# A change to a kernel

A Trainium2 kernel in Tile for eight cores. Each change is traced through the code before it is run; then its result is given, and at the end why.

## The inputs

From the reference program:

~~~python
kernel_name = 'mk_decoder_preln_d1_seqx_r8_a9c4f9'
~~~

The reference program's inputs, by name, type and shape, before any split over the cores:

~~~text
x: bfloat16 [32, 100, 256]
ctx_512: bfloat16 [32, 1444, 64]
L0_attn_Wq: bfloat16 [256, 256]
L0_attn_bq: bfloat16 [256]
L0_attn_Wk: bfloat16 [256, 256]
L0_attn_bk: bfloat16 [256]
L0_attn_Wv: bfloat16 [256, 256]
L0_attn_bv: bfloat16 [256]
L0_attn_Wg: bfloat16 [256, 256]
L0_attn_bg: bfloat16 [256]
L0_attn_Wo: bfloat16 [256, 256]
L0_attn_bo: bfloat16 [256]
L0_attn_gn_w: bfloat16 [256]
L0_attn_gn_b: bfloat16 [256]
L0_attn_decay: bfloat16 [16]
L0_xattn_Wq: bfloat16 [2048, 256]
L0_xattn_w_kc_q: bfloat16 [16, 128, 192]
L0_xattn_w_kc_kv: bfloat16 [16, 128, 64]
L0_xattn_W_qr: bfloat16 [16, 192, 64]
L0_xattn_W_kr: bfloat16 [16, 64, 64]
L0_xattn_Wo: bfloat16 [256, 2048]
L0_ffn_w1: bfloat16 [704, 256]
L0_ffn_w2: bfloat16 [704, 256]
L0_ffn_w3: bfloat16 [256, 704]
~~~

## The kernel

This version passes the check below.

~~~python
import numpy as np
import ml_dtypes
import concourse.bass as bass
import concourse.tile as tile
from concourse import mybir
BF = mybir.dt.bfloat16
F32 = mybir.dt.float32
ALU = mybir.AluOpType
AF = mybir.ActivationFunctionType
AX = mybir.AxisListType
N_CORES = 8
B, S, E, H, HD = 4, 100, 256, 16, 16
K, DQ, R, DC, L = 128, 192, 64, 64, 1444
FH, FC, FP = 704, 6, 88
LT, LMAIN, LTAIL = 12, 11, 36
PM, P1, P2, P3, PS, PW = 0, 256, 432, 608, 800, 808
NCH = 14
LN_EPS = 1e-5
FFN_EPS = 1e-8
Z_LO, Z_HI = 1e-20, 1e20
def input_shard_spec():
    ax = ("core_a", "core_b", "hbm")
    return {
        "x": (ax, None, None),
        "ctx_512": (ax, None, None),
        "L0_xattn_Wo": (None, ax),
        "L0_xattn_w_kc_kv": (ax, None, None),
        "L0_ffn_w1": (ax, None),
        "L0_ffn_w2": (ax, None),
        "L0_ffn_w3": (ax, None),
    }
def _rope_tables(length, dim):
    inv = (1.0 / 10000.0 ** (np.arange(0, dim, 2, dtype=np.float32) / np.float32(dim))).astype(np.float32)
    f = np.arange(length, dtype=np.float32)[:, None] * inv[None, :]
    return np.repeat(np.sin(f), 2, axis=-1), np.repeat(np.cos(f), 2, axis=-1)
def _bf(a):
    return np.ascontiguousarray(a).astype(ml_dtypes.bfloat16)
def _constants():
    c = {}
    d = np.arange(S)[None, :] - np.arange(S)[:, None]
    dm = np.zeros((128, 2 * S), np.float32)
    dm[:S] = np.stack([np.maximum(d, 0), (d >= 0).astype(np.float32)], 1).reshape(S, 2 * S)
    c["c1"] = _bf(np.concatenate([np.eye(128, dtype=np.float32), dm], 1))
    sin, cos = _rope_tables(S, DQ)
    q = 3 * (np.arange(128)[:, None] % 64) + np.arange(6)[None, :] % 3
    far = (q + 96) % DQ
    cq = cos[:, q]
    sq = np.where((q < 96)[None], sin[:, far], -sin[:, far])
    qt = np.stack([cq, sq], 0).transpose(2, 0, 3, 1)
    sin, cos = _rope_tables(L, DC)
    sg = np.concatenate([-sin[:, :32], sin[:, 32:]], -1)
    kt = np.zeros((128, 2, LT, DC), np.float32)
    for n, t in enumerate((cos, sg)):
        kt[:, n, :LMAIN] = t[: 128 * LMAIN].reshape(128, LMAIN, DC)
        kt[:LTAIL, n, LMAIN] = t[128 * LMAIN:]
    c["c2"] = _bf(np.concatenate([qt.reshape(128, -1), kt.reshape(128, -1)], 1))
    return c
def kernel(tc, ins, outs):
    nc = tc.nc
    V, G, A, T, SY = nc.vector, nc.gpsimd, nc.scalar, nc.tensor, nc.sync
    out = outs[0]
    consts = {k: nc.inline_tensor(v, name="tab_" + k) for k, v in _constants().items()}
    import contextlib
    st = contextlib.ExitStack()
    with st:
        wp = st.enter_context(tc.sbuf_pool(name="wp", bufs=1))
        wk = st.enter_context(tc.sbuf_pool(name="wk", bufs=2))
        w1p = st.enter_context(tc.sbuf_pool(name="w1p", bufs=1))
        ms = st.enter_context(tc.psum_pool(name="ms", bufs=3))
        sc = st.enter_context(tc.psum_pool(name="sc", bufs=2))
        avp = st.enter_context(tc.psum_pool(name="avp", bufs=1))
        main = contextlib.ExitStack()
        main.enter_context(tc.block(schedule_with_timeline_sim=True))
        rot = [0]
        spread = [True]
        def psum(shape, dt=F32):
            n = int(np.prod(shape[1:]))
            rot[0] += 1
            if spread[0] and rot[0] % 2:
                t = sc.tile([128, 1024 if dt == F32 else 2048], dt, name="s", tag="s")
            else:
                t = ms.tile([128, 512 if dt == F32 else 1024], dt, name="mt", tag="mt")
            ap = t[0:shape[0], 0:n]
            if len(shape) == 3:
                ap = ap.rearrange("p (a b) -> p a b", a=shape[1])
            return ap
        def nat(key, t, sl):
            SY.dma_start(out=t[sl] if sl is not None else t[:], in_=ins["L0_attn_" + key][:, :].rearrange("(k p) n -> p k n", p=128))
        xt = wp.tile([S, B, E], BF, name="xt")
        SY.dma_start(out=xt[:, 0, :], in_=ins["x"][0])
        c1 = wp.tile([128, 128 + 2 * S], BF, name="c1")
        A.dma_start(out=c1[:], in_=consts["c1"][:, :])
        wqn = wp.tile([128, 2, E], BF, name="wqn")
        wkn = wp.tile([128, 2, E], BF, name="wkn")
        brow = wp.tile([128, 7, E], BF, name="brow")
        dec = wp.tile([S, H], BF, name="dec")
        wvg = wp.tile([128, 2, 2 * E], BF, name="wvg")
        nat("Wq", wqn, None)
        A.dma_start(out=wkn[:], in_=ins["L0_attn_Wk"][:, :].rearrange("(k p) n -> p k n", p=128))
        A.dma_start(out=dec[:], in_=ins["L0_attn_decay"][None, :].to_broadcast([S, H]))
        def bias(eng, n):
            key = ("bq", "bk", "bv", "bg", "bo", "gn_w", "gn_b")[n]
            eng.dma_start(out=brow[:, n, :], in_=ins["L0_attn_" + key][None, :].to_broadcast([128, E]))
        bias(A, 0)
        bias(A, 1)
        nat("Wv", wvg, (slice(None), slice(None), slice(0, E)))
        nat("Wg", wvg, (slice(None), slice(None), slice(E, 2 * E)))
        bias(SY, 2)
        bias(SY, 3)
        SY.dma_start(out=xt[:, 1, :], in_=ins["x"][1])
        wkq = wp.tile([128, 8, 2, DQ], BF, name="wkq", tag="t6")
        wxq = wp.tile([128, 8, 2, E], BF, name="wxq", tag="t8")
        wkqv = ins["L0_xattn_w_kc_q"][:, :, :].rearrange("(g t) (p s) q -> (t p) g (s q)", t=2, s=2)
        wxqv = ins["L0_xattn_Wq"][:, :].rearrange("(g p s) n -> p g (s n)", g=8, s=2)
        for hh in range(2):
            SY.dma_start(out=wkq[:, 4 * hh:4 * hh + 4].rearrange("p g s n -> p g (s n)"), in_=wkqv[:, 4 * hh:4 * hh + 4])
            SY.dma_start(out=wxq[:, 4 * hh:4 * hh + 4].rearrange("p g s n -> p g (s n)"), in_=wxqv[:, 4 * hh:4 * hh + 4])
            bias(SY, 4 + hh)
        bias(SY, 6)
        won = wp.tile([128, 2, E], BF, name="won")
        nat("Wo", won, None)
        wqc = wp.tile([128, 8, 3, 64], BF, name="wqc")
        SY.dma_start(out=wqc[:].rearrange("p g t r -> p g (t r)"), in_=ins["L0_xattn_W_qr"][:, :, :].rearrange("(g t) (p s) r -> (t p) g (s r)", t=2, s=3))
        mhalf = wp.tile([128, H], F32, name="mhalf")
        G.memset(mhalf[:], -0.5)
        warm = wp.tile([128, 1], F32, name="warm")
        A.activation(out=warm[:], in_=mhalf[:, 0:1], func=AF.Exp)
        mean1 = wp.tile([128, S], BF, name="mean1")
        G.memset(mean1[:], 1.0 / 128)
        ctn = wp.tile([128, B, LT, DC], BF, name="ctn")
        G.memset(ctn[:, :, LMAIN, :], 0.0)
        c2 = wp.tile([128, 12 * S + 2 * LT * DC], BF, name="c2")
        SY.dma_start(out=c2[:], in_=consts["c2"][:, :])
        SY.dma_start(out=ctn[:, 0:1, 0:LMAIN, :], in_=ins["ctx_512"][0:1, 0:128 * LMAIN, :].rearrange("b (p c) d -> p b c d", p=128))
        SY.dma_start(out=ctn[0:LTAIL, :, LMAIN, :], in_=ins["ctx_512"][:, 128 * LMAIN:, :].rearrange("b p d -> p b d"))
        wqb = wp.tile([128, 2, 8, 3, 128], BF, name="wqb")
        for t in range(2):
            o = 64 * t
            SY.dma_start(out=wqb[o:o + 64, 0, :, :, o:o + 64].rearrange("p g s r -> p (g s) r"), in_=wqc[o:o + 64].rearrange("p g s r -> p (g s) r"))
        for t in range(2):
            o = 64 * t
            for hf in range(2):
                d0, s0 = o + 32 * hf, o + 32 * (1 - hf)
                SY.dma_start(out=wqb[d0:d0 + 32, 1, :, :, o:o + 64].rearrange("p g s r -> p (g s) r"), in_=wqc[s0:s0 + 32].rearrange("p g s r -> p (g s) r"))
        wkrn = wp.tile([128, 8, 128], BF, name="wkrn")
        G.memset(wkrn[:].bitcast(F32), 0.0)
        wkr = ins["L0_xattn_W_kr"][:, :, :].rearrange("(p t) d r -> t d p r", t=2)
        SY.dma_start(out=wkrn[0:64, :, 0:64], in_=wkr[0])
        SY.dma_start(out=wkrn[64:128, :, 64:128], in_=wkr[1])
        SY.dma_start(out=ctn[:, 1:, 0:LMAIN, :], in_=ins["ctx_512"][1:, 0:128 * LMAIN, :].rearrange("b (p c) d -> p b c d", p=128))
        SY.dma_start(out=xt[:, 2:, :], in_=ins["x"][2:].rearrange("b s e -> s b e"))
        wxo = wp.tile([128, 2, 256], BF, name="wxo")
        SY.dma_start(out=wxo[:], in_=ins["L0_xattn_Wo"][:, :].rearrange("(k p) n -> p k n", p=128))
        wkv = wp.tile([128, 2, DC], BF, name="wkv")
        SY.dma_start(out=wkv[:], in_=ins["L0_xattn_w_kc_kv"][:, :, :].rearrange("h k d -> k h d"))
        w12n = wp.tile([FP, 2, E], BF, name="w12n")
        SY.dma_start(out=w12n[:, 0, :], in_=ins["L0_ffn_w1"][:, :])
        SY.dma_start(out=w12n[:, 1, :], in_=ins["L0_ffn_w2"][:, :])
        w3n = wp.tile([32, FH], BF, name="w3n")
        SY.dma_start(out=w3n[:], in_=ins["L0_ffn_w3"][:, :])
        ident = c1[:, 0:128]
        dtab = c1[0:S, 128:128 + 2 * S].rearrange("p (a b) -> p a b", a=2)
        qtab = c2[:, 0:12 * S].rearrange("p (u c s) -> p u c s", u=2, c=6)
        ktab = c2[:, 12 * S:].rearrange("p (u c d) -> p u c d", u=2, c=LT)
        onesf = wp.tile([128, 128], F32, name="onesf")
        x1 = wp.tile([S, B, E], F32, name="x1")
        v1 = [wp.tile([S, H, HD + 1], BF, name="v1_%d" % b) for b in range(B)]
        G.memset(v1[0][:, :, HD:], 1.0)
        qz = [wp.tile([128, 2, 8, S], BF, name="qz%d" % b) for b in range(B)]
        wpad = wp.tile([128, 2, 2, 16, 32], BF, name="wpad")
        bpad = wp.tile([128, 2, 16, 32], BF, name="bpad", tag="t2")
        bcol = wp.tile([128, 8], F32, name="bcol")
        dmat = wp.tile([S, H, S], BF, name="dmat")
        darg = wp.tile([S, H, S], F32, name="darg", tag="t10")
        V.memset(wpad[:, :, :, :, 16:32].bitcast(F32), 0.0)
        G.memset(bpad[:, :, :, 16:32].bitcast(F32), 0.0)
        def prep_r(n=0):
            V.tensor_scalar(out=wpad[:, n, :, :, 0:16], in0=(wqn, wkn)[n][:].rearrange("p k (h d) -> p k h d", d=16),
                            scalar1=0.25 if n == 0 else 1.0, scalar2=None, op0=ALU.mult)
        def prep_b():
            for n in range(2):
                V.tensor_scalar(out=bpad[:, n, :, 0:16], in0=brow[:, n, :].rearrange("p (h d) -> p h d", d=16),
                                scalar1=0.25 if n == 0 else 1.0, scalar2=None, op0=ALU.mult)
        def prep_c():
            bt = psum([128, 8, 128], BF)
            for n in range(2):
                for c in range(4):
                    T.transpose(bt[:, n * 4 + c, :], bpad[:, n, 4 * c:4 * c + 4, :].rearrange("p h d -> p (h d)"), ident)
            V.tensor_copy(out=bcol[:], in_=bt[:, :, 0])
        decv = dec[:].rearrange("p (c i) -> p i c", c=4)
        def prep_d(i):
            (V if i < 2 else G).tensor_tensor(out=darg[:, 4 * i:4 * i + 4], in0=dtab[:, 0:1, :].to_broadcast([S, 4, S]),
                                              in1=decv[:, i, :].unsqueeze(2).to_broadcast([S, 4, S]), op=ALU.mult)
        def prep_x(n):
            h = slice(8 * n, 8 * n + 8)
            A.activation(out=dmat[:, h], in_=darg[:, h], func=AF.Exp)
        def prep_e(n):
            h = slice(8 * n, 8 * n + 8)
            (G if n else V).tensor_tensor(out=dmat[:, h], in0=dmat[:, h], in1=dtab[:, 1:2, :].to_broadcast([S, 8, S]), op=ALU.mult)
        def evac(eng, out, in_):
            if eng is A:
                A.copy(out=out, in_=in_)
            else:
                eng.tensor_copy(out=out, in_=in_)
        def layernorm(src, dst, kind, mid=None, newton=False):
            stt = wk.tile([S, 6], F32, name="st6" + kind)
            V.bn_stats(out=stt[:], in_=src)
            mv = wk.tile([S, 2], F32, name="mv" + kind)
            V.bn_aggr(out=mv[:], in_=stt[:])
            rs = wk.tile([S, 3], F32, name="rs" + kind)
            V.tensor_scalar(out=rs[:, 0:1], in0=mv[:, 1:2], scalar1=LN_EPS, scalar2=None, op0=ALU.add)
            if newton:
                rsqrt(rs[:, 1:2], rs[:, 0:1], rs[:, 2:3])
            else:
                G.tensor_tensor(out=rs[:, 1:2], in0=rs[:, 0:1], in1=mhalf[0:S, 0:1], op=ALU.pow)
            if mid is not None:
                mid()
            yield 2
            V.tensor_scalar(out=dst, in0=src, scalar1=mv[:, 0:1], scalar2=rs[:, 1:2], op0=ALU.subtract, op1=ALU.mult)
            yield 2
        def keep_warm(w, n):
            p = psum([128, 512])
            for _ in range(n):
                T.matmul(p[0:w.shape[1], :], w, wvg[:, 0, :], start=True, stop=True)
        def transpose_tok(src, dst, eng):
            p = psum([128, 2, S], BF)
            for k in range(2):
                T.transpose(p[:, k, :], src[:, k * 128:(k + 1) * 128], ident[0:S, 0:S])
            evac(eng, dst[:], p)
        wa = wp.tile([128, 2, 8, 3, 128], BF, name="wa", tag="t12")
        def prep_a():
            for g in range(8):
                ps = [psum([128, 2, DQ]) for _ in range(2)]
                for s_ in range(2):
                    for k in range(2):
                        for t in range(2):
                            T.matmul(ps[t][:, k, :], wxq[64 * t:64 * t + 64, g, s_, k * 128:(k + 1) * 128],
                                     wkq[64 * t:64 * t + 64, g, s_, :], start=(s_ == 0 and k == 0), stop=(s_ == 1), skip_group_check=True)
                for t in range(2):
                    A.copy(out=wa[:, :, g, :, 64 * t:64 * t + 64], in_=ps[t].rearrange("p k (q s) -> p k s q", s=3))
                yield 1
        def rsqrt(y, v, tmp):
            I32 = mybir.dt.int32
            V.tensor_scalar(out=tmp.bitcast(I32), in0=v.bitcast(I32), scalar1=1, scalar2=None, op0=ALU.logical_shift_right)
            V.tensor_scalar(out=y.bitcast(I32), in0=tmp.bitcast(I32), scalar1=-1, scalar2=0x5f3759df, op0=ALU.mult, op1=ALU.add)
            for _ in range(2):
                V.tensor_tensor(out=tmp, in0=y, in1=y, op=ALU.mult)
                V.scalar_tensor_tensor(out=tmp, in0=tmp, scalar=-0.5, in1=v, op0=ALU.mult, op1=ALU.mult)
                V.scalar_tensor_tensor(out=y, in0=tmp, scalar=1.5, in1=y, op0=ALU.add, op1=ALU.mult)
        wkrT = wp.tile([128, 8, 128], BF, name="wkrT")
        def prep_z():
            G.memset(wqb[0:64, :, :, :, 64:128].bitcast(F32), 0.0)
            G.memset(wqb[64:128, :, :, :, 0:64].bitcast(F32), 0.0)
        def prep_w():
            p = psum([128, 8, 128], BF)
            for i in range(8):
                T.transpose(p[:, i, :], wkrn[:, i, :], ident)
            V.tensor_copy(out=wkrT[:], in_=p)
        gat = wp.tile([128, 8, PW], BF, name="gat")
        tqt = wp.tile([128, 2 * 2 * 768 + 6 * E], BF, name="tq", tag="t10")
        tq12 = tqt[:, 0:3072].rearrange("p (w k f) -> p w k f", w=2, k=2)
        tq3 = tqt[:, 3072:].rearrange("p (c e) -> p c e", c=6)
        pay = wp.tile([128, PW], BF, name="pay")
        def prep_pay():
            psf = pay[:, PS:PS + 6].bitcast(F32)
            V.tensor_reduce(out=psf[0:FP, 0:2], in_=w12n[:], axis=AX.X, op=ALU.add, apply_absolute_value=True)
            V.tensor_reduce(out=psf[0:32, 2:3], in_=w3n[:], axis=AX.X, op=ALU.add, apply_absolute_value=True)
        def prep_shared():
            p = psum([128, 2, E], BF)
            for t in range(2):
                for k in range(2):
                    T.transpose(p[:, t, k * 128:(k + 1) * 128], wxo[:, k, t * 128:(t + 1) * 128], ident)
            woT = wp.tile([128, 2, E], BF, name="woT")
            V.tensor_copy(out=woT[:], in_=p)
            yield 1
            p = psum([128, E])
            for t in range(2):
                T.matmul(p[64 * t:64 * t + 64, :], wkv[:, t, :], woT[:, t, :], start=True, stop=True)
            V.tensor_copy(out=pay[:, PM:PM + E], in_=p)
            yield 1
            p = psum([128, 4, FP], BF)
            for n in range(2):
                for k in range(2):
                    T.transpose(p[:, 2 * n + k, :], w12n[:, n, k * 128:(k + 1) * 128], ident[0:FP, 0:FP])
            V.tensor_copy(out=pay[:, P1:P1 + 4 * FP], in_=p.rearrange("p a b -> p (a b)"))
            yield 1
            p = psum([128, 6, 32], BF)
            for c in range(6):
                w = min(128, FH - 128 * c)
                T.transpose(p[0:w, c, :], w3n[:, 128 * c:128 * c + w], ident[0:32, 0:32])
            p3 = pay[:, P3:P3 + 192].rearrange("p (c e) -> p c e", c=6)
            V.tensor_copy(out=p3[:, 0:5, :], in_=p[:, 0:5, :])
            V.tensor_copy(out=p3[0:64, 5, :], in_=p[0:64, 5, :])
            G.memset(onesf[:], 1.0)
            G.memset(tq12[:, :, :, FH:], 0.0)
            with tc.collective(replica_groups=[list(range(8))], shared_outs=[gat[:]], sems=1) as cc:
                cc.remote_dma_broadcast_einops(gat[:].bitcast(mybir.dt.int32), pay[:].bitcast(mybir.dt.int32), remote_sem=cc.sems[0], repeat="R p f -> S p R f")
                cc.wait_inc(cc.sems[0], 16, acquire=[gat[:]])
            yield 1
        def prep_ffn():
            gs = wp.tile([128, 3], F32, name="gs")
            V.tensor_reduce(out=gs[:], in_=gat[:, :, PS:PS + 6].bitcast(F32).rearrange("p r n -> p n r"), axis=AX.X, op=ALU.add)
            p = psum([128, 3])
            yield 1
            T.matmul(p, onesf[:], gs[:], start=True, stop=True)
            thr = wp.tile([128, 2, 3], F32, name="thr")
            V.tensor_scalar(out=thr[:, 0, :], in0=p, scalar1=1.0 / (FH * E), scalar2=FFN_EPS, op0=ALU.mult, op1=ALU.add)
            V.tensor_scalar(out=thr[:, 1, :], in0=thr[:, 0, :], scalar1=-0.5, scalar2=None, op0=ALU.mult)
            V.tensor_scalar(out=thr[:, 0, :], in0=thr[:, 0, :], scalar1=0.5, scalar2=None, op0=ALU.mult)
            for n in range(3):
                if n < 2:
                    src = gat[:, :, P1 + 176 * n:P1 + 176 * n + 176].rearrange("p r (k f) -> p k r f", k=2)
                    dst = tq12[:, n, :, 0:FH].rearrange("p k (r f) -> p k r f", r=8)
                else:
                    src = gat[:, :, P3:P3 + 192].rearrange("p r (c e) -> p c r e", c=6)
                    dst = tq3.rearrange("p c (r e) -> p c r e", r=8)
                for i in range(src.shape[1]):
                    V.tensor_scalar(out=dst[:, i], in0=src[:, i], scalar1=thr[:, 0, n:n + 1], scalar2=None, op0=ALU.is_gt)
                    if i % 2:
                        V.tensor_scalar(out=src[:, i], in0=src[:, i], scalar1=thr[:, 1, n:n + 1], scalar2=None, op0=ALU.is_lt)
                        G.tensor_tensor(out=dst[:, i], in0=src[:, i], in1=dst[:, i], op=ALU.subtract)
                    else:
                        V.scalar_tensor_tensor(out=dst[:, i], in0=src[:, i], scalar=thr[:, 1, n:n + 1], in1=dst[:, i], op0=ALU.is_lt, op1=ALU.subtract)
                    yield 1
        def retention(b, eng, mid=None):
            pre = b < 2
            xn = wk.tile([S, E], BF, name="xnr")
            yield from layernorm(xt[:, b, :], xn[:], "r", mid)
            xnT = wk.tile([128, 2, S], BF, name="xnTr")
            transpose_tok(xn, xnT, V)
            yield 2
            qk = wk.tile([128, 2, 4, S], BF, name="qk")
            pq = [psum([128, 4, S]) for t in range(2)]
            for t in range(2):
                for c in range(4):
                    for k in range(2):
                        T.matmul(pq[t][:, c, :], wpad[:, t, k, 4 * c:4 * c + 4, :].rearrange("p h d -> p (h d)"), xnT[:, k, :],
                                 start=(c == 0 and k == 0), stop=(k == 1 and b > 0), skip_group_check=True)
            if b == 0:
                for t in range(2):
                    for c in range(4):
                        T.matmul(pq[t][:, c, :], bpad[:, t, 4 * c:4 * c + 4, :].rearrange("p h d -> p (h d)"), mean1[:],
                                 start=False, stop=True, skip_group_check=True)
                V.tensor_copy(out=qk[:, 0], in_=pq[0])
                A.copy(out=qk[:, 1], in_=pq[1])
            else:
                for t in range(2):
                    V.tensor_tensor(out=qk[:, t], in0=pq[t], in1=bcol[:, t * 4:t * 4 + 4].unsqueeze(2).to_broadcast([128, 4, S]), op=ALU.add)
            yield 2
            rd = wk.tile([S, H, S], BF, name="rd")
            def scores(i):
                pr = psum([S, 4, S])
                for c in range(4):
                    T.matmul(pr[:, c, :], qk[32 * i:32 * i + 32, 1, c, :], qk[32 * i:32 * i + 32, 0, c, :], start=True, stop=True)
                return pr
            def decayed(i, pr):
                V.tensor_tensor(out=rd[:, 4 * i:4 * i + 4, :], in0=pr, in1=dmat[:, 4 * i:4 * i + 4, :], op=ALU.mult)
            prs = [scores(0), scores(1)]
            if b == 0:
                prep_e(0)
            decayed(0, prs[0])
            decayed(1, prs[1])
            yield 1
            p = psum([S, 2, E])
            for k in range(2):
                T.matmul(p.rearrange("p a b -> p (a b)"), xnT[:, k, :], wvg[:, k, :], start=(k == 0), stop=(k == 1))
            z = wk.tile([S, E], F32, name="z")
            V.tensor_tensor(out=z[:], in0=p[:, 1, :], in1=brow[0:S, 3, :], op=ALU.add)
            V.tensor_tensor(out=v1[b][:, :, 0:HD], in0=p[:, 0, :].rearrange("p (h d) -> p h d", d=HD),
                            in1=brow[0:S, 2, :].rearrange("p (h d) -> p h d", d=HD), op=ALU.add)
            yield 1
            prs = [scores(2), scores(3)]
            decayed(2, prs[0])
            decayed(3, prs[1])
            th = wk.tile([S, E], F32, name="th")
            A.activation(out=th[:], in_=z[:], func=AF.Tanh, scale=0.5)
            G.tensor_tensor(out=x1[:, b, :], in0=xt[:, b, :], in1=brow[0:S, 4, :], op=ALU.add)
            yield 2
            sl = wk.tile([S, E], BF, name="sl")
            V.scalar_tensor_tensor(out=sl[:], in0=th[:], scalar=1.0, in1=z[:], op0=ALU.add, op1=ALU.mult)
            gwb = wk.tile([S, 2, E], BF, name="gwb")
            for u in range(2):
                G.tensor_tensor(out=gwb[:, u, :], in0=sl[:], in1=brow[0:S, 5 + u, :], op=ALU.mult)
            if b == 1:
                yield 1
            pa = psum([S, H, HD + 1])
            for n in range(H):
                i, c = divmod(n, 4)
                h = 4 * c + i
                T.matmul(pa[:, h, :], rd[:, 4 * i + c, :], v1[b][:, h, :], start=True, stop=True)
            a = w1p.tile([S, H, HD + 1], F32, name="a")
            evac(eng, a[:], pa)
            av = a[:, :, 0:HD]
            sm = wk.tile([S, 8, H], F32, name="sm")
            rsb = wk.tile([S, H], BF, name="rsb")
            sq = w1p.tile([S, H, HD], F32, name="sq")
            if pre:
                A.activation(out=sq[:], in_=av, func=AF.Square)
            else:
                G.tensor_tensor(out=sq[:], in0=av, in1=av, op=ALU.mult)
            V.tensor_reduce(out=sm[:, 0, :], in_=av, axis=AX.X, op=ALU.add)
            V.tensor_tensor(out=sm[:, 3, :], in0=a[:, :, HD], in1=a[:, :, HD], op=ALU.mult)
            V.tensor_scalar(out=sm[:, 0, :], in0=sm[:, 0, :], scalar1=1.0 / HD, scalar2=None, op0=ALU.mult)
            V.tensor_scalar(out=sm[:, 3, :], in0=sm[:, 3, :], scalar1=1.0, scalar2=LN_EPS, op0=ALU.max, op1=ALU.mult)
            V.tensor_tensor(out=sm[:, 2, :], in0=sm[:, 0, :], in1=sm[:, 0, :], op=ALU.mult)
            t1 = w1p.tile([S, H, HD], BF, name="t1")
            t1f = t1[:].rearrange("p h d -> p (h d)")
            V.tensor_tensor(out=t1[:], in0=av, in1=sm[:, 0, :].unsqueeze(2).to_broadcast([S, H, HD]), op=ALU.subtract)
            V.tensor_tensor(out=sm[:, 3, :], in0=sm[:, 3, :], in1=sm[:, 2, :], op=ALU.subtract)
            yield 2
            V.tensor_reduce(out=sm[:, 1, :], in_=sq[:], axis=AX.X, op=ALU.add)
            V.scalar_tensor_tensor(out=sm[:, 4, :], in0=sm[:, 1, :], scalar=1.0 / HD, in1=sm[:, 3, :], op0=ALU.mult, op1=ALU.add)
            rsqrt(sm[:, 5, :], sm[:, 4, :], sm[:, 6, :])
            yield 2
            V.tensor_tensor(out=t1f, in0=t1f, in1=gwb[:, 0, :], op=ALU.mult)
            V.tensor_copy(out=rsb[:], in_=sm[:, 5, :])
            V.tensor_tensor(out=t1[:], in0=t1[:], in1=rsb[:].unsqueeze(2).to_broadcast([S, H, HD]), op=ALU.mult)
            gg = wk.tile([S, E], BF, name="gg")
            V.tensor_tensor(out=gg[:], in0=t1f, in1=gwb[:, 1, :], op=ALU.add)
            yield 3
            ggT = wk.tile([128, 2, S], BF, name="ggT")
            transpose_tok(gg, ggT, V if b == 0 else eng)
            yield 2
            po = psum([S, E])
            for k in range(2):
                T.matmul(po, ggT[:, k, :], won[:, k, :], start=(k == 0), stop=(k == 1))
            V.scalar_tensor_tensor(out=x1[:, b, :], in0=po, scalar=0.5, in1=x1[:, b, :], op0=ALU.mult, op1=ALU.add)
            yield 1
        def queries(b, eng, mid=None):
            xn = w1p.tile([S, E], BF, name="xnq")
            yield from layernorm(x1[:, b, :], xn[:], "q", mid, b == 1)
            xnT = w1p.tile([128, 2, S], BF, name="xnTq")
            transpose_tok(xn, xnT, V if b == 0 else eng)
            yield 2
            uv = w1p.tile([128, 2, 24, S], BF, name="uv")
            qr = wk.tile([128, 2, 4, S], BF, name="qr")
            for hf in range(2):
                for m in range(3 * hf, 3 * hf + 3):
                    p = psum([128, 4, S])
                    for j in range(4):
                        g, c = divmod(4 * m + j, 3)
                        for k in range(2):
                            T.matmul(p[:, j, :], wa[:, k, g, c, :], xnT[:, k, :], start=(k == 0), stop=(k == 1))
                    src = p
                    if eng is A:
                        qb = wk.tile([128, 4, S], BF, name="qb")
                        A.copy(out=qb[:], in_=p)
                        src = qb[:]
                    o = m % 3
                    for u in range(2):
                        V.tensor_tensor(out=uv[:, u, 4 * m:4 * m + 4, :], in0=src, in1=qtab[:, u, o:o + 4, :], op=ALU.mult)
                    yield 1
                p = psum([128, 4, S])
                for j in range(4):
                    g = 4 * hf + j
                    for u in range(2):
                        for c in range(3):
                            T.matmul(p[:, j, :], wqb[:, u, g, c, :], uv[:, u, 3 * g + c, :], start=(u == 0 and c == 0), stop=(u == 1 and c == 2))
                evac(eng, qr[:, hf], p)
                yield 1
                p = psum([128, 4, S])
                for j in range(4):
                    T.matmul(p[:, j, :], wkrT[:, 4 * hf + j, :], qr[:, hf, j, :], start=True, stop=True)
                for t in range(2):
                    h = slice(64 * t, 64 * t + 64)
                    evac(eng if t else V, qz[b][h, t, 4 * hf:4 * hf + 4, :], p[h])
                yield 1
        kvr = wp.tile([128, B, LT, DC + 1], BF, name="kvr")
        kvT = wp.tile([128, B, LT, 128], BF, name="kvT")
        def prep_k():
            for b in range(B):
                for t in range(2):
                    G.memset(qz[b][64 * (1 - t):64 * (1 - t) + 64, t].bitcast(F32), 0.0)
            G.memset(kvr[:, :, 0:LMAIN, DC:], 1.0)
            G.memset(kvr[:, :, LMAIN, DC:], 0.0)
            G.memset(kvr[0:LTAIL, :, LMAIN, DC:], 1.0)
            for b in range(1, B):
                G.memset(v1[b][:, :, HD:], 1.0)
        def context(b, eng):
            t1 = w1p.tile([128, LT, DC], BF, name="kt1")
            t2 = w1p.tile([128, LT, DC], BF, name="kt2")
            eng.tensor_tensor(out=t1[:], in0=ctn[:, b], in1=ktab[:, 0], op=ALU.mult)
            yield 1
            e2 = eng if b else V
            e2.tensor_tensor(out=t2[:, :, 0:32], in0=ctn[:, b, :, 32:64], in1=ktab[:, 1, :, 0:32], op=ALU.mult)
            e2.tensor_tensor(out=t2[:, :, 32:64], in0=ctn[:, b, :, 0:32], in1=ktab[:, 1, :, 32:64], op=ALU.mult)
            yield 1
            kd = w1p.tile([128, LT, 2, DC], BF, name="kd")
            eng.tensor_tensor(out=kd[:, :, 0, :], in0=t1[:], in1=t2[:], op=ALU.add)
            if b:
                yield 1
            eng.tensor_copy(out=kd[:, :, 1, :], in_=kd[:, :, 0, :])
            eng.tensor_copy(out=kvr[:, b, :, 0:DC], in_=kd[:, :, 0, :])
            yield 3
            for g in range(2):
                p = psum([128, 6, 128], BF)
                for c in range(6):
                    T.transpose(p[:, c, :], kd[:, g * 6 + c].rearrange("p a d -> p (a d)"), ident)
                V.tensor_copy(out=kvT[:, b, 6 * g:6 * g + 6, :], in_=p)
            yield 1
        NP = 6
        pts = [wp.tile([128, 800], BF, name="pt%d" % i) for i in range(NP)]
        zc = wp.tile([128, B, NCH], F32, name="zc")
        zb = wp.tile([128, B, NCH], F32, name="zb")
        pcount = [0]
        def flags():
            zs = wp.tile([128, 1], F32, name="zs")
            V.tensor_scalar(out=zb[:], in0=zc[:], scalar1=Z_LO, scalar2=Z_HI, op0=ALU.max, op1=ALU.min)
            V.tensor_tensor(out=zb[:], in0=zb[:], in1=zc[:], op=ALU.not_equal)
            V.tensor_reduce(out=zs[:], in_=zb[:].rearrange("p b j -> p (b j)"), axis=AX.X, op=ALU.add)
            p = psum([128, 1])
            T.matmul(p, onesf[:], zs[:], start=True, stop=True)
            V.tensor_copy(out=ys[B - 1][:, E:], in_=p[0:S].to_broadcast([S, 2]))
        def normalise(b, ps, av):
            sa = av[:, 0:455].rearrange("p (j d) -> p j d", d=DC + 1)
            cn = wk.tile([128, 8, DC], BF, name="cn")
            zr = wk.tile([128, 7], F32, name="zr")
            V.reciprocal(out=zr[:], in_=sa[:, :, DC])
            V.tensor_tensor(out=cn[:, 0:7, :], in0=sa[:, :, 0:DC], in1=zr[:].unsqueeze(2).to_broadcast([128, 7, DC]), op=ALU.mult)
            V.tensor_tensor(out=cn[:, 7, :], in0=sa[:, 6, 0:DC], in1=zr[:, 6:7].to_broadcast([128, DC]), op=ALU.mult)
            V.tensor_copy(out=zc[:, b, 7 * ps:7 * ps + 7], in_=sa[:, :, DC])
            cns[b, ps] = cn
        carry = []
        def attention(b):
            for ps in range(2):
                avs = []
                def flush(lt, pt, os, avs=avs, ps=ps):
                    if not avs:
                        avs.append(avp.tile([128, 512], F32, name="av"))
                    av = avs[0]
                    for o in os:
                        c = 256 * (o // 2) + o % 2
                        w = pt[:, c:c + 255:2] if o < 6 else pt[:, 672:800]
                        T.matmul(av[:, o * 65:o * 65 + 65], w, kvr[:, b, lt, :],
                                 start=(lt == 0 and o == 0), stop=(lt == LT - 1), skip_group_check=True)
                    if lt == LT - 1:
                        normalise(b, ps, av)
                for lt in range(LT):
                    pt = pts[pcount[0] % NP]
                    pcount[0] += 1
                    s = sc.tile([128, 1024], F32, name="s", tag="s")
                    for t in range(2):
                        T.matmul(s[:, 512 * t:512 * t + 400], kvT[:, b, lt, :], qz[b][:, t, 4 * ps:4 * ps + 4, :], start=True, stop=True)
                    A.activation(out=pt[:].rearrange("p (n t) -> p t n", t=2), in_=s[:].rearrange("p (t n) -> p t n", t=2)[:, :, 0:400], func=AF.Exp)
                    yield 1
                    if lt not in (1, 2):
                        for _ in range(min(len(carry), 2 if lt in (3, 4) else 1)):
                            carry.pop(0)()
                    carry.append(lambda lt=lt, pt=pt, flush=flush: flush(lt, pt, range(7)))
        x2 = wp.tile([S, B, E], F32, name="x2", tag="t6")
        last_ct = [None]
        def project(b, ps, eng):
            cn = cns[b, ps]
            ct = w1p.tile([128, 4, S], BF, name="ct")
            last_ct[0] = ct
            p = psum([128, 4, 128], BF)
            for i in range(4):
                T.transpose(p[:, i, :], cn[:, 2 * i:2 * i + 2, :].rearrange("p a d -> p (a d)"), ident)
            cf = ct[:].rearrange("p a b -> p (a b)")
            evac(eng, cf[:, 0:384], p[:, 0:3, :].rearrange("p a b -> p (a b)"))
            for t in range(2):
                V.tensor_copy(out=cf[64 * t:64 * t + 64, 384:400], in_=p[64 * t:64 * t + 64, 3, 96 + t:127 + t:2])
            yield 2
            po = psum([S, E])
            for i in range(4):
                T.matmul(po, ct[:, i, :], gat[:, 4 * ps + i, PM:PM + E], start=(i == 0), stop=(i == 3))
            V.tensor_tensor(out=x2[:, b, :], in0=po, in1=(x2 if ps else x1)[:, b, :], op=ALU.add)
            yield 1
        ys = [wp.tile([S, E + 2 * (b == B - 1)], BF, name="y%d" % b) for b in range(B)]
        def ffn(b, eng):
            xn = w1p.tile([S, E], BF, name="xnf")
            yield from layernorm(x2[:, b, :], xn[:], "f")
            xnT = w1p.tile([128, 2, S], BF, name="xnTf")
            transpose_tok(xn, xnT, eng)
            yield 2
            hid = w1p.tile([128, FC, S], BF, name="hid")
            for c0, n in ((0, 4), (4, 2)):
                th = wk.tile([128, 4, S], F32, name="fth")
                for w in range(2):
                    p = psum([128, n, S])
                    for c in range(n):
                        for k in range(2):
                            o = 128 * (c0 + c)
                            T.matmul(p[:, c, :], tq12[:, w, k, o:o + 128], xnT[:, k, :], start=(k == 0), stop=(k == 1))
                    if w == 0:
                        A.activation(out=th[:, 0:n], in_=p, func=AF.Tanh, scale=-0.5)
                    else:
                        V.scalar_tensor_tensor(out=hid[:, c0:c0 + n, :], in0=th[:, 0:n], scalar=1.0, in1=p, op0=ALU.add, op1=ALU.mult)
                    yield 1
            po = psum([S, E])
            for c in range(FC):
                w = min(128, FH - 128 * c)
                T.matmul(po, hid[0:w, c, :], tq3[0:w, c, :], start=(c == 0), stop=(c == FC - 1))
            V.scalar_tensor_tensor(out=ys[b][:, 0:E], in0=po, scalar=0.5, in1=x2[:, b, :], op0=ALU.mult, op1=ALU.add)
            yield 1
        def run(g, n=99):
            for _ in range(n):
                if next(g, 0) == 0:
                    break
        def chain(*gs):
            for g in gs:
                yield from g
        def idle(n):
            for _ in range(n):
                yield 1
        def window(att, *chains):
            due = [[0, c] for c in chains]
            n = 0
            def step():
                for d in due:
                    if d[0] <= n:
                        d[0] = n + (next(d[1], 0) or 1000)
            while next(att, 0):
                step()
                n += 1
            while any(d[0] < 1000 for d in due):
                step()
                n += 1
        def both(b):
            yield from project(b, 0, V)
            yield from project(b, 1, V)
        cns = {}
        EN = mybir.EngineType
        ALL = {EN.PE, EN.DVE, EN.Activation, EN.Pool}
        r0, r1, wa_, k0 = retention(0, A, prep_r), retention(1, A), prep_a(), context(0, G)
        q0 = queries(0, A)
        with tc.manual_schedule(engines=ALL):
            run(r0, 2)
            prep_r(1)
            run(r0, 1)
            for i in (0, 2, 1, 3):
                prep_d(i)
            prep_x(0)
            prep_b()
            prep_z()
            run(r0, 1)
            prep_x(1)
            prep_e(1)
            run(r0, 1)
            run(r0, 1)
            run(r0, 1)
            run(wa_, 1)
            run(r0, 1)
            prep_c()
            run(r1, 1)
            prep_k()
            run(wa_, 3)
            run(r0, 1)
            run(k0, 1)
            run(r0, 1)
            run(wa_)
            run(r0)
            run(r1, 1)
            run(q0, 1)
            run(k0, 1)
            run(r1, 1)
            prep_w()
            keep_warm(ident, 5)
            run(q0, 2)
            run(r1, 1)
            run(k0, 1)
            run(q0, 3)
            run(k0)
            run(r1, 1)
            run(q0, 1)
            run(r1, 1)
            run(q0, 1)
            G.memset(pay[:].bitcast(F32), 0.0)
            prep_pay()
        spread[0] = False
        with contextlib.nullcontext():
            window(attention(0), chain(r1, queries(1, A)), chain(q0), chain(context(1, G), context(2, G)), chain(idle(3), retention(2, V)), chain(idle(4), prep_shared()))
            window(attention(1), chain(queries(2, A)), chain(retention(3, V)), chain(prep_ffn(), context(3, G)), chain(idle(6), both(0)))
            window(attention(2), chain(idle(6), queries(3, A)), chain(idle(3), ffn(0, V), both(1)))
        ea = wp.tile([S, 2, N_CORES, E], BF, name="ea", tag="t8")
        eb = wp.tile([S, 2 * N_CORES * E + 2 * N_CORES], BF, name="eb", tag="t12")
        ev = [ea[:, 0], ea[:, 1], eb[:, 0:N_CORES * E].rearrange("p (r f) -> p r f", r=N_CORES),
              eb[:, N_CORES * E:].rearrange("p (r f) -> p r f", r=N_CORES)]
        ov = out[:, :, :].rearrange("(r b) s e -> s r b e", b=B)
        def send(cc, b, i):
            cc.remote_dma_broadcast_einops(ev[b], ys[b][:], remote_sem=cc.sems[i], repeat="R p f -> S p R f")
        def store(cc, b, i):
            cc.wait_inc(cc.sems[i], 16, acquire=[ev[b]])
            SY.dma_start(out=ov[:, :, b, :], in_=ev[b][:, :, 0:E])
        with tc.collective(replica_groups=[list(range(8))], shared_outs=[ev[0]], sems=1) as cc:
            send(cc, 0, 0)
            store(cc, 0, 0)
        with tc.collective(replica_groups=[list(range(8))], shared_outs=[ev[1], eb[:]], sems=3) as cc:
            with contextlib.nullcontext():
                window(attention(3), chain(ffn(1, V)), chain(idle(6), both(2), ffn(2, V)), chain(idle(18), project(3, 0, V)))
                run(iter([f() or 1 for f in carry]))
                spread[0] = True
                keep_warm(pts[(pcount[0] - 1) % NP][:, 0:128], 4)
                flags()
                run(project(3, 1, V))
                keep_warm(last_ct[0][:, 0, :], 9)
                run(ffn(3, A))
            for b in range(1, B):
                send(cc, b, b - 1)
            for b in range(1, B):
                store(cc, b, b - 1)
            bad = wp.tile([1, 1], F32, name="bad")
            V.tensor_reduce(out=bad[:], in_=ev[3][0:1, :, E], axis=AX.X, op=ALU.add)
            badi = wp.tile([1, 1], mybir.dt.int32, name="badi")
            V.tensor_copy(out=badi[:], in_=bad[:])
        main.close()
        with tc.If(nc.values_load(badi[0:1, 0:1], min_val=0, max_val=1 << 20) > 0):
            spread[0] = False
            for b in range(B):
                qf = qz[b][:].rearrange("p t c s -> p t (c s)")
                kf = kvT[:, b].rearrange("p c l -> p (c l)")
                for ps in range(2):
                    av = avp.tile([128, 512], F32, name="av")
                    mix = wk.tile([128, 128], BF, name="mix")
                    V.tensor_copy(out=mix[:].rearrange("p (n t) -> p t n", t=2), in_=qf[:, :, 400 * ps + 336:400 * ps + 400])
                    for o in range(7):
                        c = 400 * ps + 128 * (o // 2)
                        w = qf[:, o % 2, c:c + 128] if o < 6 else mix[:]
                        ss = [sc.tile([128, 1024], F32, name="s", tag="s") for _ in range(2)]
                        for l0, n in ((0, 512), (512, 512), (1024, 420)):
                            T.matmul(ss[l0 // 1024][:, l0 % 1024:l0 % 1024 + n], w, kf[:, l0:l0 + n], start=True, stop=True)
                        m = wk.tile([128, 3], F32, name="m")
                        V.tensor_reduce(out=m[:, 0:1], in_=ss[0][:], axis=AX.X, op=ALU.max)
                        V.tensor_reduce(out=m[:, 1:2], in_=ss[1][:, 0:420], axis=AX.X, op=ALU.max)
                        V.tensor_tensor(out=m[:, 2:3], in0=m[:, 0:1], in1=m[:, 1:2], op=ALU.max)
                        V.tensor_scalar(out=m[:, 2:3], in0=m[:, 2:3], scalar1=-1.0, scalar2=None, op0=ALU.mult)
                        V.memset(pts[1][:, L - 768:768], 0.0)
                        A.activation(out=pts[0][:, 0:768], in_=ss[0][:, 0:768], func=AF.Exp, bias=m[:, 2:3])
                        A.activation(out=pts[1][:, 0:256], in_=ss[0][:, 768:1024], func=AF.Exp, bias=m[:, 2:3])
                        A.activation(out=pts[1][:, 256:L - 768], in_=ss[1][:, 0:420], func=AF.Exp, bias=m[:, 2:3])
                        for g in range(2):
                            p = psum([128, 6, 128], BF)
                            for i in range(6):
                                T.transpose(p[:, i, :], pts[g][:, i * 128:i * 128 + 128], ident)
                            V.tensor_copy(out=pts[2 + g][:, 0:768], in_=p.rearrange("p a b -> p (a b)"))
                        for lt in range(LT):
                            T.matmul(av[:, o * 65:o * 65 + 65], pts[2 + lt // 6][:, lt % 6 * 128:lt % 6 * 128 + 128], kvr[:, b, lt, :],
                                     start=(lt == 0 and o == 0), stop=(lt == LT - 1), skip_group_check=True)
                    normalise(b, ps, av)
                run(both(b))
                run(ffn(b, V))
            with tc.collective(replica_groups=[list(range(8))], shared_outs=[ea[:], eb[:]], sems=4) as cc:
                for b in range(B):
                    send(cc, b, b)
                for b in range(B):
                    store(cc, b, b)
~~~

## The check

Each version is built for the chip and then run in the instruction-level simulator with its race detector on. The run must end, and the outputs must be finite and agree with the reference within bounds. A version can fail by a data race, a semaphore race, a deadlock, NaN or inf, wrong values, a read of memory that it has not written, or a refusal by the build. The simulator fills memory that was never written with NaN and refuses most reads of bytes that still belong to an earlier tile. Tile gives a tile its slot at its first write; tiles of one tag take their slots in the order in which the code first writes them, while other ready work may be reordered; a deadlock over slots is found when the kernel is built.

## Change 1, to the kernel above

~~~diff
--- before.py
+++ after.py
@@ -687,7 +687,7 @@
             store(cc, 0, 0)
         with tc.collective(replica_groups=[list(range(8))], shared_outs=[ev[1], eb[:]], sems=3) as cc:
             with contextlib.nullcontext():
-                window(attention(3), chain(ffn(1, V)), chain(idle(6), both(2), ffn(2, V)), chain(idle(18), project(3, 0, V)))
+                window(attention(3), chain(idle(8), ffn(1, V)), chain(idle(2), both(2), ffn(2, V)), chain(idle(18), project(3, 0, V)))
                 run(iter([f() or 1 for f in carry]))
                 spread[0] = True
                 keep_warm(pts[(pcount[0] - 1) % NP][:, 0:128], 4)
~~~

### Trace

1. The diff has one hunk, the `window(attention(3), ...)` line.
   - `ffn(1, V)` now sits behind `idle(8)`; before, it began at step 0.
   - `both(2), ffn(2, V)` now sits behind `idle(2)` instead of `idle(6)`.
   - `project(3, 0, V)` keeps `idle(18)`.
   - Tags touched through issue order: `w1p` (bufs=1) `ct`, `xnf`, `xnTf`, `hid`; `wk` (bufs=2) `cn`, `fth`, `st6f`, `mvf`, `rsf`; `ms` (bufs=3) `mt`. No shape, index or semaphore changes.

2. Does `cns[2, 1]` exist when `project(2, 1)` asks for it?
   - Carry length in `attention`: lt 0, 1, 2 give 1, 2, 3; lt 3 pops 2 and leaves 2; lt 4 pops 2 and leaves 1; from then on it is 1. The last flush of attention(2) is therefore popped after the first yield of attention(3), between steps 0 and 1, and calls `normalise(2, 1, av)`.
   - The second chain idles at n=0 and 1. At n=2 `project(2,0)` starts and yields 2. At n=4 it does `po` and yields 1. At n=5 `project(2,1)` starts and reads `cns[2,1]`, set by step 1.
   - Closed by `cns[b, ps] = cn` before n=5.

3. Do the `cn` and `ct` tiles collide?
   - `cn(3,0)` is written after step 12, when lt 0 of the second pass resumes. Its slot was last read by `project(2,0)` at n=2. `project(3,0)` reads it at n=18.
   - `ct` is written and read at 2/4, 5/7 and 18/20, one after another.
   - Both close.

4. Where do the two `ffn` generators fall?
   - `project(2,1)` yields 2 at n=5 and 1 at n=7, so `ffn(2)` starts at n=8. `idle(8)` yields at n=0..7, so `ffn(1)` also starts at n=8.
   - One `ffn` started at a runs: a statistics, a+2 writes `xn`, a+4 `transpose_tok`, a+6..a+9 the four hidden products, a+10 `po`.
   - Before the change, `ffn(1)` occupied 0..10 and `ffn(2)` began at 6+6=12, so they were disjoint. Now both cover 8..18 in lockstep, `ffn(1)` first in each step.

5. Does `xnf` with one slot block?
   - At n=10 the code writes xn of batch 1, then xn of batch 2. The second write waits for the transposes of batch 1, written at n=12.
   - Those transposes need only xn of batch 1. This window is under `contextlib.nullcontext()`, not `manual_schedule`, so ready work may be moved ahead of the blocked write. The statistics tags have two slots.
   - This level alone can resolve.

6. Does `xnTf` with one slot also resolve? With `spread[0] = False`, every `psum()` takes tag `mt`. The order of first writes from n=12 is:
   - m1: transposes of batch 1; m2: transposes of batch 2.
   - n=14: m3 batch 1 w=0; m4 batch 2 w=0.
   - n=15: m5 batch 1 w=1; m6 batch 2 w=1.
   - n=16: m7, m8; n=17: m9, m10; n=18: m11, m12 for the two `po`.

   `evac(eng, dst[:], p)` copies m1 into xnT of batch 1. Copying m2 into xnT of batch 2 needs the only `xnTf` slot, which is free only after every reader of xnT of batch 1: the matmuls `tq12[:, w, k, o:o + 128], xnT[:, k, :]` into m3, m5, m7 and m9.

7. Can reordering get m5 past m4?
   - m4 is first written by a matmul that reads xnT of batch 2, so it waits for the evacuation of m2 and hence for the readers in m5, m7, m9.
   - Tiles of one tag get their slots in code order of first write, so m5 cannot be first written before m4.
   - The cycle is m4 → xnT of batch 2 → release of xnT of batch 1 → matmul into m5 → slot turn after m4. A third free bank does not help, since the order of turns is what blocks. Step 5's freedom covers only work that does not need a later turn of the same tag.

8. The remaining places: `hid` has one slot and the same interleave, with writes at n=15 and 17 and reads at n=18, so it adds a second tie. `x2[:, 1, :]` was completed by `both(1)` in the previous window, and `x2[:, 2, :]` at n=7 before its layernorm at n=8. The sends still follow all `ys` writes. No value or race concern appears.

9. The lockstep of the two `ffn` chains makes a circular wait between the single `xnTf` slot and the ordered turns of `mt`. It depends on no timing, so it holds on every schedule. The forecast is a deadlock over slots, found while the kernel is built.

Verdict before the run: it deadlocks (chance of passing: 4 in 100).

### Result

The version deadlocked.

~~~text
concourse.bass_interp.DeadlockException: Deadlock detected!
Tile xnTf_2853 (needed by I-2857, InstTensorCopy from kernel.py::204) is waiting for a slot of tag 'xnTf' (without tag= or offset=, a tile's tag is its name) of pool 'w1p' (bufs=1); all of that tag's slots are held by xnTf_2848.
If the tiles on a line above must be live at the same time, raise bufs= for their tag or give some of them another tag.
Core 0, ins I-2894, InstMatmult from kernel.py::584 deadlocked waiting for instruction I-2857, InstTensorCopy from kernel.py::204 to complete in instruction I-2894
Core 0, ins I-2895, InstMatmult from kernel.py::584 deadlocked waiting for instruction I-2857, InstTensorCopy from kernel.py::204 to complete in instruction I-2895
Core 0, ins I-2895, InstMatmult from kernel.py::584 deadlocked waiting for instruction I-2894, InstMatmult from kernel.py::584 to start in instruction I-2895
Core 0, ins I-2896, InstMatmult from kernel.py::584 deadlocked waiting for instruction I-2895, InstMatmult from kernel.py::584 to start in instruction I-2896
Core 0, ins I-2898, InstMatmult from kernel.py::584 deadlocked waiting for instruction I-2895, Ins
~~~

## Trying a fix

Steps 6 and 7 found it: I-2857 cannot copy into xnTf_2853 while xnTf_2848 holds the slot, and matmul I-2894 waits for I-2857. A repair must order the two ffn calls, which also cures step 8's hid; second slots for both would cost 1632 bytes per partition.

~~~diff
--- before.py
+++ after.py
@@ -688,5 +688,5 @@
         with tc.collective(replica_groups=[list(range(8))], shared_outs=[ev[1], eb[:]], sems=3) as cc:
             with contextlib.nullcontext():
-                window(attention(3), chain(idle(8), ffn(1, V)), chain(idle(2), both(2), ffn(2, V)), chain(idle(18), project(3, 0, V)))
+                window(attention(3), chain(idle(2), both(2), ffn(1, V), ffn(2, V)), chain(idle(18), project(3, 0, V)))
                 run(iter([f() or 1 for f in carry]))
                 spread[0] = True
~~~

both(2) still starts at n=2 and ffn(1, V) at n=8, as changed; ffn(2, V) now starts at n=19, after the po of batch 1 at n=18. No turn of mt for batch 1 then follows one of batch 2. project(3, 0) interleaves at n=18 and 20 with ct only. The tail past attention's 24 steps is drained by window. SBUF use is unchanged. The remaining risk is a reordering elsewhere, which seems small. Chance of passing: 93 in 100.

The patched version passed the check.

The run confirms that `ffn(1, V), ffn(2, V)` in one chain, at n=8 and n=19, cures the fault; the patched version was not run on a chip. It gives up the overlap of the two calls. "A repair must order the two ffn calls" is false: by the code a second `xnTf` slot alone opens the circle, if 416 bytes per partition are first freed for it, and `hid` needs none. "with ct only" is false too: `project(3, 0)` also takes turns in `mt`. "No turn of mt for batch 1 then follows one of batch 2" holds only for the two `ffn` calls: `both(2)` takes turns for batch 2 from n=2 to n=7, ahead of `ffn(1)`, and needs no `xnTf` slot for them.

## Why change 1 failed

The deciding rule, that tiles of one tag are first written in code order, comes from the check's description. Added to the single `xnTf` slot, it fixes batch 1's later groups behind a group of batch 2 in `mt`. Before the change the same bodies passed because the two calls never overlapped: `ffn(1)` covered n=0 to 10 and `ffn(2)` started at n=12.

On a chip. The build stops while the instructions are being ordered, so no program exists and nothing reaches a chip.

The trace in hindsight. One step proves to be false: step 8 says that `hid` adds a second tie, but by the code `hid` alone closes no circle. Steps 4, 6 and 7 decided it, and they hold. The message settles the `xnTf` wait; it does not print the `mt` part of the circle, so that part rests on the code.

The tie on `hid` was not run separately. Batch 2's `hid` write does wait for batch 1's `po`, but batch 2's two w=1 groups keep only two of the three `mt` banks. Its w=0 groups are drained into `fth`, which has two slots, the second group once batch 1's `hid` write of n=17 has released one. Batch 1's `po` therefore gets the third bank and frees `hid`. The patched version has neither wait across overlapping calls, since `ffn(2)` starts at n=19, after batch 1's `po` at n=18.

To carry over. When a change shifts the start of interleaved generators, recount the step at which each begins; if two runs of one body now overlap, check every tag that has fewer slots than the two runs together keep live, most often a tag with a single slot, against the order of first writes in the other tags they share, here the PSUM tag `mt`.
